# A change to a kernel

A Trainium2 kernel in raw Bass. Each change is traced through the code before it is run; then its result is given, and at the end why.

## The inputs

From the reference program:

~~~python
kernel_name = 'mk_recurrent_d1_jaxref_r4_dbd21a'
_drawn_inputs = setup_inputs
def setup_inputs(seed: int=0):
    np.random.seed(seed)
    _w = jnp.asarray
    def _L0_attn_setup():
        import jax, jax.numpy as jnp
        import numpy as np
        K_FACTOR = 0.5
        key = jax.random.key(seed)
        k1, k2, k3, k4 = jax.random.split(key, 4)
        B, S, H, I = (1, 512, 1024, 2752)
        x = jax.random.normal(k1, (B, S, H), dtype=jnp.float32)
        w_gate = jax.random.normal(k2, (I, H), dtype=jnp.float32) * 0.02
        w_up = jax.random.normal(k3, (I, H), dtype=jnp.float32) * 0.02
        w_down = jax.random.normal(k4, (H, I), dtype=jnp.float32) * 0.02
        return {'x': x, 'w_gate': w_gate, 'w_up': w_up, 'w_down': w_down}
    _L0_attn_in = _L0_attn_setup()
    def _L0_ffn_setup():
        import jax, jax.numpy as jnp
        import numpy as np
        D = 1024
        F = 2752
        B, S = (4, 512)
        key = jax.random.key(seed)
        k_x, k_g, k_u, k_d = jax.random.split(key, 4)
        scale = 0.02
        return {'x': jax.random.normal(k_x, (B, S, D), dtype=jnp.float32), 'W_gate': jax.random.normal(k_g, (F, D), dtype=jnp.float32) * scale, 'W_up': jax.random.normal(k_u, (F, D), dtype=jnp.float32) * scale, 'W_down': jax.random.normal(k_d, (D, F), dtype=jnp.float32) * scale}
    _L0_ffn_in = _L0_ffn_setup()
    _d = {'L0_attn_x': _L0_attn_in['x'], 'L0_attn_w_gate': _L0_attn_in['w_gate'], 'L0_attn_w_up': _L0_attn_in['w_up'], 'L0_attn_w_down': _L0_attn_in['w_down'], 'L0_ffn_W_gate': _L0_ffn_in['W_gate'], 'L0_ffn_W_up': _L0_ffn_in['W_up'], 'L0_ffn_W_down': _L0_ffn_in['W_down']}
    _x0 = _d['L0_attn_x']
    _d['L0_attn_x'] = jax.random.normal(jax.random.fold_in(jax.random.key(seed), 1), (4, 512, 1024), dtype=_x0.dtype)
    del _x0
    return _d
def setup_inputs(seed=0):
    import zlib
    import numpy as np
    out = dict(_drawn_inputs(seed))
    spreads = {}
    factors = {}
    for name, (base, spread) in spreads.items():
        noise = np.random.default_rng([zlib.crc32(name.encode()), seed]).standard_normal(out[name].shape)
        drawn = base * np.exp(spread * noise) if base else spread * noise
        out[name] = jnp.asarray(drawn.astype(out[name].dtype))
    for name, factor in factors.items():
        out[name] = (out[name] * factor).astype(out[name].dtype)
    return out
~~~

## The kernel

This version passes the check below. Parts that the changes do not touch are left out, as marked.

~~~python
from contextlib import ExitStack
import concourse.bass as bass
from concourse import mybir
F32 = mybir.dt.float32
F32R = mybir.dt.float32r
U32 = mybir.dt.uint32
I16 = mybir.dt.int16
BF16 = mybir.dt.bfloat16
ALU = mybir.AluOpType
ACT = mybir.ActivationFunctionType
P = 128
TOKENS = 2048
H = 1024
I = 2752
K_ZERO = int(0.5 * I)
EPS = 1e-5
TB = 512
# ... lines 18 to 32 stand in the diff
ROUNDS = 31
THREES = 5
BITS_B = NJ + THREES
BITS_D = ROUNDS - BITS_B
DVE_ROWS = 2
ACT_ROWS = NT - DVE_ROWS
# ... lines 39 to 48 stand in the diff
    names = iter(range(100))
    with ExitStack() as ctx:
        place = [base]
        def at(name, words_shape, dt, offset):
            return nc.alloc_sbuf_tensor_at(name, [P, *words_shape], dt, offset=offset)
        def take(nbytes):
            got = place[0]
            place[0] += -(-nbytes // 32) * 32
            assert place[0] <= nc.sbuf_usable_end, place[0]
            return got
        def sem(name):
            return ctx.enter_context(nc.semaphore(name))
        xn_at = take(2 * KC * TB * 4)
        xnT = at("xnT", [2, KC, TB], F32R, xn_at)
        hid_ring = at("hid_ring", [RING, 2, TB], F32R, xn_at)
        key_buf = at("key_buf", [NJ * TB], F32, take(NJ * TB * 4))
# ... lines 65 to 71 stand in the diff
        x_res = hid_buf[:, NT * H:2 * NT * H].rearrange("p (t h) -> p t h", t=NT)
        ring_at = take(RING * 2 * H * 4)
        w_hi = [at(f"w_hi{q}", [H], F32R, ring_at + q * 8 * H) for q in range(RING)]
        w_lo = [at(f"w_lo{q}", [H], F32R, ring_at + q * 8 * H + 4 * H) for q in range(RING)]
        w_raw = [at(f"w_raw{q}", [H], F32, ring_at + q * 8 * H + 4 * H) for q in range(RING)]
        ranks = at("ranks", [I], I16, take(2 * I))
        signs = at("signs", [I], BF16, take(2 * I))
        ident = at("ident", [P], F32, take(4 * P))
        def small(name, shape, dt=F32):
# ... lines 81 to 95 left out
        limits = small("limits", [NT])
# ... lines 97 to 100 left out
        ps = ctx.enter_context(nc.psum_tensor("ps", [P, 8, TB], F32))
        landed = [sem(f"landed{q}") for q in range(RING)]
# ... lines 103 to 109 stand in the diff
        xn_turned = sem("xn_turned")
        xn_hi = sem("xn_hi")
        xn_ready = sem("xn_ready")
        a_mm = sem("a_mm")
        a_silu = sem("a_silu")
        a_prod = sem("a_prod")
        a_free = sem("a_free")
        b_silu = sem("b_silu")
        b_free = sem("b_free")
        hid_hi = sem("hid_hi")
        hid_lo = sem("hid_lo")
# ... lines 121 to 124 left out
        ha_odd = sem("ha_odd")
        ad_mm = sem("ad_mm")
        ad_free = sem("ad_free")
        out_ready = sem("out_ready")
        stored = sem("stored")
        sel_init = sem("sel_init")
        sel_step = sem("sel_step")
        cand_ready = sem("cand_ready")
# ... lines 133 to 140 left out
        consts = sem("consts")
        hid_used = tiles_done
        block = ctx.enter_context(nc.Block())
# ... lines 144 to 177 stand in the diff
                pe.wait_ge(lo_ready, n + 1)
            def down(b, m, j, q, hid_n, mm, order=range(NT), bank_free=None):
                weights(b * TILES + m)
                pe.wait_ge(hid_lo, hid_n + 1)
                s = q[1]
                q = q[0]
                last = j == NJ - 1
                for t in order:
                    for semaphore, value in bank_free(t) if bank_free else ():
# ... lines 187 to 192 stand in the diff
                    for half in range(2):
                        pe.matmul(ps[:, 2 * t + half, :], hi, w_lo[q][:, half * TB:(half + 1) * TB],
# ... lines 195 to 203 stand in the diff
                pe.wait_ge(xn_normed, b * NT + NT)
                for k in range(KC):
                    pe.wait_ge(ad_free, b * NT + (k // 2 + 1))
# ... lines 207 to 251 stand in the diff
                with pe.Fori(1, LOOP4) as i:
                    for r in range(RING):
                        down(b, i * RING + (BD0 + r), None, (r, r), b * (2 * NJ) + i * RING + r, bd_mm)
                for j in range(LOOP4 * RING, NJ):
                    down(b, BD0 + j, j, (j % RING, j % RING), b * (2 * NJ) + j, bd_mm)
                pe.wait_ge(masked, b * NT + NT)
# ... lines 258 to 267 stand in the diff
                    return [(ha_even, b * (NJ // 2) + turns), (ha_odd, b * (NJ // 2) + turns)]
                down(b, AD0, 0, (2, 0), b * (2 * NJ) + NJ, ad_mm, order=(3, 0, 1, 2), bank_free=after_turn)
                for j in range(1, RING):
                    down(b, AD0 + j, j, ((j + 2) % RING, j % RING), b * (2 * NJ) + (NJ + j), ad_mm)
                with pe.Fori(1, LOOP4) as i:
                    for r in range(RING):
                        down(b, i * RING + (AD0 + r), None, ((r + 2) % RING, r), b * (2 * NJ) + i * RING + (NJ + r), ad_mm)
                for j in range(LOOP4 * RING, NJ):
# ... lines 276 to 286 stand in the diff
                    if t > DVE_ROWS:
                        act.wait_ge(act_counted, n * ACT_ROWS + (t - DVE_ROWS))
                    act.activation(signs[:, :], keys[:, t, :], ACT.Sign, bias=cand_f[:, t:t + 1], scale=-1.0,
                                   accum_out=counts[:, t:t + 1]).then_inc(act_counted, 1)
# ... lines 291 to 340 stand in the diff
                        hid_split((r + 3) % RING, hid_b[:, bass.ds(i * RING + (r + 3), 1), :].rearrange("p o n -> p (o n)"))
# ... lines 342 to 351 stand in the diff
                            act.wait_ge(found_ready, b + 1)
                        act.wait_ge(signs_used, b * NT + (t + 1))
                        act.activation(signs[:, :], keys[:, t, :], ACT.Sign, bias=found_f[:, t:t + 1], scale=-1.0,
                                       accum_out=sign_sum[:, t:t + 1]).then_inc(signed, 1)
                for t in range(NT):
                    if t < NT - 1:
                        act.wait_ge(bd_mm, b * (NT - 1) + (t + 1))
                    else:
                        act.wait_ge(tiles_done, b * TILES + (AD0 + RING))
# ... lines 361 to 367 stand in the diff
                        hid_split(c, hid_a[:, c, :])
                act.wait_ge(ha_even, b * (NJ // 2) + NJ // 2)
# ... lines 370 to 420 stand in the diff
            dve.sem_inc(signs_used, 1)
            dve.wait_ge(consts, 2)
            NORM_STEPS = 4 + 9
            def norm(n):
                done = [0]
                def step(ins):
# ... lines 427 to 434 stand in the diff
                dve.memset(var[:, :], EPS)
                for t in range(NT):
                    ins = dve.bn_aggr(mean_var[:, t, :], stats[:, t, :, :])
                step(ins)
                step(dve.tensor_tensor(var[:, :], mean_var[:, :, 1], var[:, :], ALU.add))
                step(dve.tensor_scalar(rstd[:, :].bitcast(U32), var[:, :].bitcast(U32), -0.5, float(0x5F3759DF), ALU.mult, ALU.add))
                for _ in range(3):
                    step(dve.scalar_tensor_tensor(out=newton[:, :], in0=rstd[:, :], scalar=-0.5, in1=var[:, :], op0=ALU.mult, op1=ALU.mult))
# ... lines 443 to 445 left out
                for t in range(NT):
                    dve.tensor_scalar(prods[:, t, 0:H], prods[:, t, 0:H], mean_var[:, t, 0:1], rstd[:, t:t + 1],
                                      ALU.subtract, ALU.mult).then_inc(xn_normed, 1)
            ROUND_STEPS = DVE_ROWS + 3
            def search_round(n):
                for t in range(DVE_ROWS):
                    if t > 0:
                        dve.wait_ge(sel_step, n * ROUND_STEPS + t)
                    dve.tensor_scalar(ranks[:, :], keys[:, t, :], cand_f[:, t:t + 1], 0.0, ALU.is_lt, ALU.add,
                                      accum_out=counts[:, t:t + 1]).then_inc(sel_step, 1)
                base = n * ROUND_STEPS
                dve.wait_ge(sel_step, base + DVE_ROWS)
                dve.wait_ge(act_counted, n * ACT_ROWS + ACT_ROWS)
                dve.tensor_tensor(accept[:, :], counts[:, :], limits[:, :], ALU.is_le).then_inc(sel_step, 1)
                dve.wait_ge(sel_step, base + (DVE_ROWS + 1))
                dve.tensor_scalar(bit[:, :], bit[:, :], 1, None, ALU.logical_shift_right).then_inc(sel_step, 1)
# ... lines 462 to 498 stand in the diff
                with dve.Fori(0, SEARCH4) as i:
                    for r in range(RING):
                        hid_lo_part((r + 3) % RING, hid_b[:, bass.ds(i * RING + (r + 3), 1), :].rearrange("p o n -> p (o n)"),
                                    b * (2 * NJ) + i * RING + (r + 3))
                        if r % 2 == 0:
                            dve.wait_ge(cand_ready, b * (ROUNDS + 1) + i * 2 + (BITS_B + r // 2 + 1))
                            search_round(b * ROUNDS + i * 2 + (BITS_B + r // 2))
                CHECK_STEPS = ACT_ROWS + 2
                def check_found():
                    dve.tensor_tensor(cand[:, :], found[:, :], ones[:, :], ALU.add).then_inc(chk_step, 1)
                    dve.wait_ge(chk_step, b * CHECK_STEPS + 1)
                    for t in range(DVE_ROWS, NT):
                        dve.tensor_scalar(ranks[:, :], keys[:, t, :], cand_f[:, t:t + 1], 0.0, ALU.is_lt, ALU.add,
                                          accum_out=counts[:, t:t + 1]).then_inc(chk_step, 1)
                        dve.wait_ge(chk_step, b * CHECK_STEPS + (t - DVE_ROWS + 2))
                    dve.tensor_scalar(accept[:, DVE_ROWS:NT], counts[:, DVE_ROWS:NT], K_ZERO - 0.5, None, ALU.is_le).then_inc(chk_step, 1)
                    dve.wait_ge(chk_step, b * CHECK_STEPS + CHECK_STEPS)
                    dve.memset(bit[:, :], 0)
                    dve.copy_predicated(found[:, DVE_ROWS:NT], accept[:, DVE_ROWS:NT], cand[:, DVE_ROWS:NT]).then_inc(found_ready, 1)
                def mask(t):
# ... lines 519 to 526 left out
                    dve.scalar_tensor_tensor(out=need2[:, :], in0=ranks[:, I - 1:I], scalar=0.5, in1=sign_sum[:, t:t + 1],
                                             op0=ALU.mult, op1=ALU.subtract).then_inc(tie_step, 1)
                    dve.wait_ge(tie_step, base + 3)
                    if 2 * K_ZERO != I:
                        raise NotImplementedError("another share of zeros")
# ... lines 532 to 535 left out
                    dve.sem_inc(signs_used, 1)
# ... lines 537 to 543 stand in the diff
                        check_found()
                    elif j % 2 == 1 and (j - SEARCH4 * RING - 1) // 2 < NT:
                        mask((j - SEARCH4 * RING - 1) // 2)
                dve.wait_ge(masked, b * NT + NT)
                for j in range(0, NJ, 2):
                    dve.wait_ge(turned, b * NJ + (j + 1))
                    dve.tensor_copy(hid_a[:, j, :], ps[:, j % 8, :]).then_inc(ha_even, 1)
                    c = (j - EARLY - 1) // 4
                    if j > EARLY and (j - EARLY - 1) % 4 == 0 and c < AHEAD:
                        hid_lo_part(c, hid_a[:, c, :], b * (2 * NJ) + (NJ + c))
                with dve.Fori(0, LOOP4) as i:
                    for r in range(RING):
# ... lines 556 to 562 stand in the diff
                        dve.wait_ge(ad_mm, b * (NT - 1) + (t + 1))
                    else:
                        dve.wait_ge(tiles_done, b * TILES + (TILES + RING))
                    dve.wait_ge(g_ready, b * NT + (t + 1))
                    dve.tensor_tensor(silu_g[:, t, :], ps[:, 2 * t:2 * t + 2, :], silu_g[:, t, :], ALU.mult).then_inc(ad_free, 1)
def kernel(L0_attn_x, L0_attn_w_gate, L0_attn_w_up, L0_attn_w_down, L0_ffn_W_gate, L0_ffn_W_up, L0_ffn_W_down):
# ... lines 569 to 586 stand in the diff
    build(nc, *args, out)
    r = run_bass_kernel_spmd(nc, [arrays], core_ids=[0])
    return r.results[0]["out"].reshape(L0_attn_x.shape)
~~~

## The check

Each version is built for the chip and then run in the instruction-level simulator with its race detector on. The run must end, and the outputs must be finite and agree with the reference within bounds. A version can fail by a data race, a semaphore race, a deadlock, NaN or inf, wrong values, a read of memory that it has not written, or a refusal by the build. The simulator fills memory that was never written with NaN and refuses most reads of bytes that still belong to an earlier tile.

## Change 1, to the kernel above

~~~diff
--- before.py
+++ after.py
@@ -18,15 +18,18 @@
 NB = TOKENS // TB
 NT = TB // P
 KC = H // P
-SLAB = 344
+SLAB = 512
 NS = I // SLAB
+REST = I - NS * SLAB
+SLABS = NS + 1
 NJ = -(-I // P)
-IP = NJ * P
+TAIL = I - (NJ - 1) * P
 RING = 4
 AHEAD = RING - 1
-A_TILES = NS * KC
+A_TILES = NS * KC + KC // 2
 B_TILES = 2 * NJ
 TILES = A_TILES + B_TILES + 2 * NJ
+REST0 = NS * KC
 B0 = A_TILES
 BD0 = B0 + B_TILES
 AD0 = BD0 + NJ
@@ -39,10 +42,14 @@
 LOOP4 = NJ // 4 - 1
 EARLY = 9
 SEARCH4 = BITS_D // 2
-assert NS * SLAB == I and A_TILES % RING == 0 and B0 % RING == 0 and BD0 % RING == 0
-assert AD0 % RING == 2 and TILES % RING == 0 and NJ == 4 * LOOP4 + 6 and 2 * SEARCH4 == BITS_D and 4 * SEARCH4 + 1 + 2 * NT < NJ
+assert 4 * REST * 4 <= 4 * H and REST0 % RING == 0 and 2 * TAIL == P and NJ % 2 == 0 and B0 % RING == 0 and BD0 % RING == 0
+assert KC // 2 == RING and AD0 % RING == 2 and TILES % RING == 0 and NJ == 4 * LOOP4 + 6 and 2 * SEARCH4 == BITS_D and 4 * SEARCH4 + 1 + 2 * NT < NJ
 assert I % 2 == 0 and TOKENS % TB == 0
-def build(nc, x, w_a, w_b, wd_b, wd_a, out):
+def width(m):
+    if REST0 <= m < B0:
+        return 4 * REST
+    return H // 2 if BD0 - 2 <= m < BD0 else H
+def build(nc, x, w_a, w_rest, w_b, w_tail, wd_b, wd_a, out):
     x_v = x.rearrange("(b t p) h -> b p t h", t=NT, p=P)
     out_v = out.rearrange("(b t p) h -> b p t h", t=NT, p=P)
     base = -(-nc.sbuf_base // 64) * 64
@@ -65,7 +72,7 @@
         keys = key_buf[:, 0:NT * I].rearrange("p (t i) -> p t i", t=NT)
         key_bits = keys.bitcast(U32)
         hid_a = key_buf[:, :].rearrange("p (j n) -> p j n", j=NJ)
-        prods = at("prods", [NT, IP], F32, take(NT * IP * 4))
+        prods = at("prods", [NT, I], F32, take(NT * I * 4))
         hid_buf = at("hid_buf", [NJ * TB], F32, take(NJ * TB * 4))
         hid_b = hid_buf[:, :].rearrange("p (j n) -> p j n", j=NJ)
         silu_g = hid_buf[:, 0:NT * H].rearrange("p (t h) -> p t h", t=NT)
@@ -103,7 +110,7 @@
         tiles_done = sem("tiles_done")
         hi_ready = sem("hi_ready")
         lo_ready = sem("lo_ready")
-        x_landed = sem("x_landed")
+        x_landed = [sem(f"x_landed{t}") for t in range(NT)]
         xres_landed = sem("xres_landed")
         ln_step = sem("ln_step")
         xn_normed = sem("xn_normed")
@@ -144,34 +151,41 @@
         @block.sync
         def _(sp):
             sp.sem_inc(tiles_done, RING)
-            sp.dma_start(prods[:, :, 0:H], x_v[0]).then_inc(x_landed, 16)
-            def load(q, first, n, src):
-                if not first:
-                    sp.wait_ge(tiles_done, n + 1)
-                width = src.shape[-1]
-                sp.dma_start(w_raw[q][:, 0:width], src).then_inc(landed[q], 16)
+            for t in range(NT):
+                sp.dma_start(prods[:, t, 0:H], x_v[0][:, t, :]).then_inc(x_landed[t], 16)
+            def load(n, m, src):
+                q = m % RING
+                sp.wait_ge(tiles_done, n + 1)
+                sp.dma_start(w_raw[q][:, 0:width(m)], src).then_inc(landed[q], 16)
+            def tile(src, at):
+                return src[bass.ds(at, 1)].rearrange("o p n -> (o p) n")
             with sp.Fori(0, NB) as b:
-                with sp.Fori(0, A_TILES // RING) as i:
+                with sp.Fori(0, REST0 // RING) as i:
                     for q in range(RING):
-                        load(q, False, b * TILES + i * RING + q, w_a[bass.ds(i * RING + q, 1)].rearrange("o p n -> (o p) n"))
-                with sp.Fori(0, B_TILES // RING) as i:
+                        load(b * TILES + i * RING + q, q, tile(w_a, i * RING + q))
+                for m in range(REST0, B0):
+                    load(b * TILES + m, m, w_rest[m - REST0])
+                with sp.Fori(0, B_TILES // RING - 1) as i:
                     for q in range(RING):
-                        load(q, False, b * TILES + (B0 + q) + i * RING, w_b[bass.ds(i * RING + q, 1)].rearrange("o p n -> (o p) n"))
+                        load(b * TILES + (B0 + q) + i * RING, B0 + q, tile(w_b, i * RING + q))
+                for m in range(BD0 - RING, BD0):
+                    load(b * TILES + m, m, w_b[m - B0] if m < BD0 - 2 else w_tail[m - (BD0 - 2)])
                 with sp.Fori(0, NJ // RING) as i:
                     for q in range(RING):
-                        load(q, False, b * TILES + (BD0 + q) + i * RING, wd_b[bass.ds(i * RING + q, 1)].rearrange("o p n -> (o p) n"))
+                        load(b * TILES + (BD0 + q) + i * RING, BD0 + q, tile(wd_b, i * RING + q))
                 for j in range(NJ // RING * RING, NJ):
-                    load(j % RING, False, b * TILES + (BD0 + j), wd_b[j])
+                    load(b * TILES + (BD0 + j), BD0 + j, wd_b[j])
                 for j in range(6):
-                    load((AD0 + j) % RING, False, b * TILES + (AD0 + j), wd_a[j])
+                    load(b * TILES + (AD0 + j), AD0 + j, wd_a[j])
                 sp.wait_ge(tiles_done, b * TILES + (AD0 + 2 + RING))
                 sp.dma_start(x_res, x_v[bass.ds(b, 1)].rearrange("o p t h -> (o p) t h")).then_inc(xres_landed, 16)
-                sp.dma_start(prods[:, :, 0:H], x_v[bass.ds((b + 1) % NB, 1)].rearrange("o p t h -> (o p) t h")).then_inc(x_landed, 16)
+                for t in range(NT):
+                    sp.dma_start(prods[:, t, 0:H], x_v[bass.ds((b + 1) % NB, 1), :, t, :].rearrange("o p h -> (o p) h")).then_inc(x_landed[t], 16)
                 with sp.Fori(0, (NJ - 6) // RING) as i:
                     for q in range(RING):
-                        load(q, False, b * TILES + (AD0 + 6 + q) + i * RING, wd_a[bass.ds(i * RING + (6 + q), 1)].rearrange("o p n -> (o p) n"))
+                        load(b * TILES + (AD0 + 6 + q) + i * RING, AD0 + 6 + q, tile(wd_a, i * RING + (6 + q)))
             for q in range(AHEAD):
-                load(q, False, NB * TILES + q, w_a[q])
+                load(NB * TILES + q, q, w_a[q])
         @block.tensor
         def _(pe):
             def weights(n):
@@ -187,6 +201,14 @@
                         pe.wait_ge(semaphore, value)
                     hi = hid_ring[:, s, 0, t * P:(t + 1) * P]
                     lo = hid_ring[:, s, 1, t * P:(t + 1) * P]
+                    if last:
+                        for part, stop in ((w_hi[q], False), (w_lo[q], True)):
+                            for half in range(2):
+                                ins = pe.matmul(ps[:, 2 * t + half, :], hi, part[:, half * TB:(half + 1) * TB],
+                                                start=False, stop=stop)
+                        if t < NT - 1:
+                            ins.then_inc(mm, 1)
+                        continue
                     for half in range(2):
                         pe.matmul(ps[:, 2 * t + half, :], hi, w_hi[q][:, half * TB:(half + 1) * TB],
                                   start=(j == 0), stop=False)
@@ -195,9 +217,7 @@
                                   start=False, stop=False)
                     for half in range(2):
                         ins = pe.matmul(ps[:, 2 * t + half, :], lo, w_hi[q][:, half * TB:(half + 1) * TB],
-                                        start=False, stop=last)
-                    if last and t < NT - 1:
-                        ins.then_inc(mm, 1)
+                                        start=False, stop=False)
                 ins.then_inc(tiles_done, 1)
             pe.wait_ge(ident_ready, 2)
             with pe.Fori(0, NB) as b:
@@ -207,45 +227,65 @@
                     for t in range(NT):
                         ins = pe.transpose(ps[:, k, t * P:(t + 1) * P], prods[:, t, k * P:(k + 1) * P], ident[:, :])
                     ins.then_inc(xn_turned, 1)
+                def a_products(k, q, gate, up, n, first_of_slab):
+                    wide = gate.stop - gate.start
+                    first, last = k == 0, k == KC - 1
+                    for t in range(NT):
+                        if first:
+                            pe.wait_ge(a_free, first_of_slab + (t + 1))
+                            pe.wait_ge(xn_ready, b * KC + (2 * t + 2))
+                        hi = xnT[:, 0, k, t * P:(t + 1) * P]
+                        lo = xnT[:, 1, k, t * P:(t + 1) * P]
+                        pe.matmul(ps[:, 2 * t, 0:wide], hi, w_hi[q][:, gate], start=first, stop=False)
+                        pe.matmul(ps[:, 2 * t, 0:wide], hi, w_lo[q][:, gate], start=False, stop=False)
+                        pe.matmul(ps[:, 2 * t + 1, 0:wide], hi, w_hi[q][:, up], start=first, stop=False)
+                        pe.matmul(ps[:, 2 * t + 1, 0:wide], hi, w_lo[q][:, up], start=False, stop=False)
+                        pe.matmul(ps[:, 2 * t, 0:wide], lo, w_hi[q][:, gate], start=False, stop=last)
+                        ins = pe.matmul(ps[:, 2 * t + 1, 0:wide], lo, w_hi[q][:, up], start=False, stop=last)
+                        if last and t < NT - 1:
+                            ins.then_inc(a_mm, 1)
+                    return ins
                 with pe.Fori(0, NS) as s:
                     for k in range(KC):
-                        q = k % RING
-                        weights(b * TILES + s * KC + k)
-                        for t in range(NT):
-                            if k == 0:
-                                pe.wait_ge(a_free, b * (NS * NT) + s * NT + (t + 1))
-                                pe.wait_ge(xn_ready, b * KC + (2 * t + 2))
-                            hi = xnT[:, 0, k, t * P:(t + 1) * P]
-                            lo = xnT[:, 1, k, t * P:(t + 1) * P]
-                            gate, up = slice(0, SLAB), slice(SLAB, 2 * SLAB)
-                            first, last = k == 0, k == KC - 1
-                            pe.matmul(ps[:, 2 * t, 0:SLAB], hi, w_hi[q][:, gate], start=first, stop=False)
-                            pe.matmul(ps[:, 2 * t, 0:SLAB], hi, w_lo[q][:, gate], start=False, stop=False)
-                            pe.matmul(ps[:, 2 * t + 1, 0:SLAB], hi, w_hi[q][:, up], start=first, stop=False)
-                            pe.matmul(ps[:, 2 * t + 1, 0:SLAB], hi, w_lo[q][:, up], start=False, stop=False)
-                            pe.matmul(ps[:, 2 * t, 0:SLAB], lo, w_hi[q][:, gate], start=False, stop=last)
-                            ins = pe.matmul(ps[:, 2 * t + 1, 0:SLAB], lo, w_hi[q][:, up], start=False, stop=last)
-                            if last and t < NT - 1:
-                                ins.then_inc(a_mm, 1)
+                        n = b * TILES + s * KC + k
+                        weights(n)
+                        a_products(k, k % RING, slice(0, SLAB), slice(SLAB, 2 * SLAB), n,
+                                   b * (SLABS * NT) + s * NT).then_inc(tiles_done, 1)
+                for k in range(KC):
+                    n = b * TILES + (REST0 + k // 2)
+                    if k % 2 == 0:
+                        weights(n)
+                    at_col = k % 2 * 2 * REST
+                    ins = a_products(k, k // 2 % RING, slice(at_col, at_col + REST), slice(at_col + REST, at_col + 2 * REST), n,
+                                     b * (SLABS * NT) + NS * NT)
+                    if k % 2 == 1:
                         ins.then_inc(tiles_done, 1)
-                with pe.Fori(0, NJ // 2) as i:
+                def b_tile(q, bank, chunks, first, last):
+                    for n, k in enumerate(chunks):
+                        hi = w_hi[q][:, n * P:(n + 1) * P]
+                        lo = w_lo[q][:, n * P:(n + 1) * P]
+                        pe.matmul(ps[:, bank, :], hi, xnT[:, 0, k, :], start=(first and n == 0), stop=False)
+                        pe.matmul(ps[:, bank, :], hi, xnT[:, 1, k, :], start=False, stop=False)
+                        ins = pe.matmul(ps[:, bank, :], lo, xnT[:, 0, k, :], start=False, stop=(last and k == KC - 1))
+                    ins.then_inc(tiles_done, 1)
+                def b_chunk(i, c):
+                    pe.wait_ge(b_free, b * NJ + i * 2 + (c + 1))
+                    pe.wait_ge(a_free, b * (SLABS * NT) + (SLABS * NT + c + 1))
+                    for u in range(2):
+                        weights(b * TILES + i * RING + (B0 + 2 * c + u))
+                        if not isinstance(i, int) or c == 0:
+                            b_tile(2 * c + u, 2 * c + u, range(KC), True, True)
+                        else:
+                            b_tile(2 * c + u, 2 * c, range(u * KC // 2, (u + 1) * KC // 2), u == 0, u == 1)
+                with pe.Fori(0, NJ // 2 - 1) as i:
                     for c in range(2):
-                        pe.wait_ge(b_free, b * NJ + i * 2 + (c + 1))
-                        pe.wait_ge(a_free, b * (NS * NT) + (NS * NT + c + 1))
-                        for u in range(2):
-                            q = 2 * c + u
-                            weights(b * TILES + i * RING + (B0 + q))
-                            for k in range(KC):
-                                hi = w_hi[q][:, k * P:(k + 1) * P]
-                                lo = w_lo[q][:, k * P:(k + 1) * P]
-                                pe.matmul(ps[:, q, :], hi, xnT[:, 0, k, :], start=(k == 0), stop=False)
-                                pe.matmul(ps[:, q, :], hi, xnT[:, 1, k, :], start=False, stop=False)
-                                ins = pe.matmul(ps[:, q, :], lo, xnT[:, 0, k, :], start=False, stop=(k == KC - 1))
-                            ins.then_inc(tiles_done, 1)
+                        b_chunk(i, c)
+                for c in range(2):
+                    b_chunk(NJ // 2 - 1, c)
                 def after_b(t):
                     if t < 2:
                         return [(b_free, b * NJ + (NJ + t + 1))]
-                    return [(a_free, b * (NS * NT) + (NS * NT + t + 1))]
+                    return [(a_free, b * (SLABS * NT) + (SLABS * NT + t + 1))]
                 down(b, BD0, 0, (0, 0), b * (2 * NJ), bd_mm, order=(2, 3, 0, 1), bank_free=after_b)
                 for j in range(1, RING):
                     down(b, BD0 + j, j, (j % RING, j % RING), b * (2 * NJ) + j, bd_mm)
@@ -258,10 +298,13 @@
                 for j in range(NJ):
                     if j < 8:
                         pe.wait_ge(g_ready, b * NT + (j // 2 + 1))
-                    else:
+                    elif j < NJ - 1:
                         pe.wait_ge((ha_even, ha_odd)[j % 2], b * (NJ // 2) + (j - 8) // 2 + 1)
+                    if j == NJ - 2:
+                        pe.wait_ge(ha_odd, b * (NJ // 2) + (j - 7) // 2 + 1)
+                    rows = P if j < NJ - 1 else TAIL
                     for t in range(NT):
-                        ins = pe.transpose(ps[:, j % 8, t * P:(t + 1) * P], prods[:, t, j * P:(j + 1) * P], ident[:, :])
+                        ins = pe.transpose(ps[0:rows, j % 8, t * P:(t + 1) * P], prods[:, t, j * P:j * P + rows], ident[:, :])
                     ins.then_inc(turned, 1)
                 def after_turn(t):
                     turns = (NJ - 1 - 2 * t) // 8 * 4 + t + 1
@@ -276,11 +319,12 @@
                     down(b, AD0 + j, j, ((j + 2) % RING, j % RING), b * (2 * NJ) + (NJ + j), ad_mm)
         @block.scalar
         def _(act):
-            def hi(q, turn, width):
+            def hi(turn, m):
+                q, w = m % RING, width(m % TILES)
                 act.wait_ge(landed[q], turn * 16 + 16)
-                act.activation(w_hi[q][:, 0:width], w_raw[q][:, 0:width], ACT.Copy).then_inc(hi_ready, 1)
-            def hid_split(dst, src):
-                act.activation(hid_ring[:, dst, 0, :], src, ACT.Copy).then_inc(hid_hi, 1)
+                act.activation(w_hi[q][:, 0:w], w_raw[q][:, 0:w], ACT.Copy).then_inc(hi_ready, 1)
+            def hid_split(dst, src, rows=P):
+                act.activation(hid_ring[0:rows, dst, 0, :], src[0:rows], ACT.Copy).then_inc(hid_hi, 1)
             def count(n, extra):
                 act.wait_ge(cand_ready, n + extra + 1)
                 for t in range(DVE_ROWS, NT):
@@ -291,50 +335,64 @@
             act.wait_ge(consts, 1)
             act.activation(need2[:, :], need2[:, :], ACT.Silu)
             for q in range(AHEAD):
-                hi(q, 0, 2 * SLAB)
+                hi(0, q)
             with act.Fori(0, NB) as b:
                 turn = b * (TILES // RING)
                 for k in range(KC):
                     act.wait_ge(xn_turned, b * KC + (k + 1))
                     act.activation(xnT[:, 0, k, :], ps[:, k, :], ACT.Copy).then_inc(xn_hi, 1)
-                def silu_a(s, t):
+                def silu_a(s, t, wide, last_tile):
                     if t < NT - 1:
-                        act.wait_ge(a_mm, b * (NS * (NT - 1)) + s * (NT - 1) + (t + 1))
+                        act.wait_ge(a_mm, b * (SLABS * (NT - 1)) + s * (NT - 1) + (t + 1))
                     else:
-                        act.wait_ge(tiles_done, b * TILES + s * KC + (KC + RING))
-                    act.activation(keys[:, t, bass.ds(s * SLAB, SLAB)], ps[:, 2 * t, 0:SLAB], ACT.Silu).then_inc(a_silu, 1)
+                        act.wait_ge(tiles_done, last_tile + 1 + RING)
+                    act.activation(keys[:, t, bass.ds(s * SLAB, wide)], ps[:, 2 * t, 0:wide], ACT.Silu).then_inc(a_silu, 1)
                 with act.Fori(0, NS - 1) as s:
                     for k in range(AHEAD, KC + AHEAD):
                         if k == KC + AHEAD - 1:
                             for t in range(NT):
-                                silu_a(s, t)
-                        hi(k % RING, turn + s * (KC // RING) + k // RING, 2 * SLAB)
-                for k in range(AHEAD, KC + AHEAD):
-                    if k == KC + AHEAD - 1:
+                                silu_a(s, t, SLAB, b * TILES + s * KC + (KC - 1))
+                        hi(turn + s * (KC // RING) + k // RING, k)
+                for m in range(REST0 - KC + AHEAD, B0 + AHEAD):
+                    if m == REST0 + AHEAD - 1:
                         for t in range(NT):
-                            silu_a(NS - 1, t)
-                    hi(k % RING, turn + ((NS - 1) * KC + k) // RING, 2 * SLAB if k < KC else H)
-                act.wait_ge(stored, b * 16 + 16)
-                for first, end, rounds in ((0, THREES, 3), (THREES, NJ // 2, 2)):
+                            silu_a(NS - 1, t, SLAB, b * TILES + (REST0 - 1))
+                    if m == B0 + AHEAD - 1:
+                        for t in range(NT):
+                            silu_a(NS, t, REST, b * TILES + (B0 - 1))
+                    hi(turn + m // RING, m)
+                act.wait_ge(stored, b * (16 * NT) + 16)
+                def b_silu_chunk(i, c, rows, tiles):
+                    act.wait_ge(tiles_done, b * TILES + i * RING + (B0 + tiles + RING))
+                    dst = hid_b[0:rows, bass.ds(i * 2 + c, 1), :].rearrange("p o n -> p (o n)")
+                    act.activation(dst, ps[0:rows, 2 * c, :], ACT.Silu).then_inc(b_silu, 1)
+                for first, end, rounds in ((0, THREES, 3), (THREES, NJ // 2 - 2, 2)):
                     with act.Fori(first, end) as i:
                         n = b * ROUNDS + i * rounds + first * (3 - rounds)
                         for c in range(2):
                             m = B0 + 2 * c
-                            hi((m + 3) % RING, turn + i + (m + 3) // RING, H)
-                            act.wait_ge(tiles_done, b * TILES + i * RING + (m + 1 + RING))
-                            act.activation(hid_b[:, bass.ds(i * 2 + c, 1), :].rearrange("p o n -> p (o n)"), ps[:, 2 * c, :],
-                                           ACT.Silu).then_inc(b_silu, 1)
+                            hi(turn + i + (m + 3) // RING, m + 3)
+                            b_silu_chunk(i, c, P, 2 * c + 1)
                             count(n + c, b)
-                            hi((m + 4) % RING, turn + i + (m + 4) // RING, H)
+                            hi(turn + i + (m + 4) // RING, m + 4)
                         if rounds == 3:
                             count(n + 2, b)
+                for j in range(NJ - 4, NJ):
+                    i, c = j // 2, j % 2
+                    m = B0 + 2 * j
+                    hi(turn + (m + 3) // RING, m + 3)
+                    if j < NJ - 1:
+                        b_silu_chunk(i, c, P, 2 * c + 1)
+                    count(b * ROUNDS + (j + THREES), b)
+                    hi(turn + (m + 4) // RING, m + 4)
+                b_silu_chunk(NJ // 2 - 1, 1, TAIL, RING)
                 act.wait_ge(hid_used, b * TILES + (BD0 + RING))
                 for j in range(AHEAD):
                     act.wait_ge(b_free, b * NJ + (j + 3))
                     hid_split(j, hid_b[:, j, :])
                 with act.Fori(0, SEARCH4) as i:
                     for r in range(RING):
-                        hi((r + 3) % RING, turn + i + (BD0 + r + 3) // RING, H)
+                        hi(turn + i + (BD0 + r + 3) // RING, BD0 + r + 3)
                         act.wait_ge(hid_used, b * TILES + i * RING + (BD0 + r + RING))
                         if r == 0:
                             act.wait_ge(b_free, b * NJ + (NJ + 2))
@@ -342,10 +400,10 @@
                         if r % 2 == 0:
                             count(b * ROUNDS + i * 2 + (BITS_B + r // 2), b)
                 for j in range(SEARCH4 * RING, NJ):
-                    hi((j + 3) % RING, turn + (BD0 + j + 3) // RING, H)
+                    hi(turn + (BD0 + j + 3) // RING, BD0 + j + 3)
                     if j + AHEAD < NJ:
                         act.wait_ge(hid_used, b * TILES + (BD0 + j + RING))
-                        hid_split((j + 3) % RING, hid_b[:, j + AHEAD, :])
+                        hid_split((j + 3) % RING, hid_b[:, j + AHEAD, :], P if j + AHEAD < NJ - 1 else TAIL)
                     t = (j - SEARCH4 * RING - 1) // 2
                     if j % 2 == 1 and t < NT:
                         if t == 0:
@@ -361,7 +419,8 @@
                     act.activation(silu_g[:, t, :], ps[:, 2 * t:2 * t + 2, :], ACT.Silu).then_inc(g_ready, 1)
                 for j in range(1, NJ, 2):
                     act.wait_ge(turned, b * NJ + (j + 1))
-                    act.activation(hid_a[:, j, :], ps[:, j % 8, :], ACT.Copy).then_inc(ha_odd, 1)
+                    rows = P if j < NJ - 1 else TAIL
+                    act.activation(hid_a[0:rows, j, :], ps[0:rows, j % 8, :], ACT.Copy).then_inc(ha_odd, 1)
                     c = (j - EARLY) // 4
                     if j >= EARLY and (j - EARLY) % 4 == 0 and c < AHEAD:
                         act.wait_ge((ha_even, ha_odd)[c % 2], b * (NJ // 2) + (c // 2 + 1))
@@ -370,51 +429,52 @@
                 act.wait_ge(ha_odd, b * (NJ // 2) + NJ // 2)
                 with act.Fori(0, LOOP4) as i:
                     for r in range(RING):
-                        hi((AD0 + r + 3) % RING, turn + i + (AD0 + r + 3) // RING, H)
+                        hi(turn + i + (AD0 + r + 3) // RING, AD0 + r + 3)
                         act.wait_ge(hid_used, b * TILES + i * RING + (AD0 + r + RING))
                         hid_split((r + 3) % RING, hid_a[:, bass.ds(i * RING + (r + 3), 1), :].rearrange("p o n -> p (o n)"))
                 for j in range(LOOP4 * RING, NJ):
-                    hi((AD0 + j + 3) % RING, turn + (AD0 + j + 3) // RING, H if j + AHEAD < NJ else 2 * SLAB)
+                    hi(turn + (AD0 + j + 3) // RING, AD0 + j + 3)
                     if j + AHEAD < NJ:
                         act.wait_ge(hid_used, b * TILES + (AD0 + j + RING))
-                        hid_split((j + 3) % RING, hid_a[:, j + AHEAD, :])
+                        hid_split((j + 3) % RING, hid_a[:, j + AHEAD, :], P if j + AHEAD < NJ - 1 else TAIL)
         @block.gpsimd
         def _(pool):
             pool.memset(ident[:, :], 0.0).then_inc(ident_ready, 1)
             pool.wait_ge(ident_ready, 1)
             pool.affine_select(out=ident[:, :], in_=ident[:, :], compare_op=ALU.not_equal, fill=1.0, base=0,
                                pattern=[[-1, P]], channel_multiplier=1).then_inc(ident_ready, 1)
-            def lo(q, n, width):
+            def lo(n, m):
+                q, w = m % RING, width(m % TILES)
                 pool.wait_ge(hi_ready, n + 1)
-                pool.tensor_tensor(w_lo[q][:, 0:width], w_raw[q][:, 0:width], w_hi[q][:, 0:width].bitcast(F32),
+                pool.tensor_tensor(w_lo[q][:, 0:w], w_raw[q][:, 0:w], w_hi[q][:, 0:w].bitcast(F32),
                                    ALU.subtract).then_inc(lo_ready, 1)
             pool.dma_start(x_res[:, 0, 0:8], x_v[0][:, 0, 0:8]).then_inc(stored, 16)
             for q in range(AHEAD):
-                lo(q, q, 2 * SLAB)
+                lo(q, q)
             with pool.Fori(0, NB) as b:
-                lo(AHEAD, b * TILES + AHEAD, 2 * SLAB)
-                with pool.Fori(1, A_TILES // RING) as i:
-                    for q in range(RING):
-                        lo(q, b * TILES + i * RING + q, 2 * SLAB)
-                with pool.Fori(B0 // RING, TILES // RING) as i:
-                    for q in range(RING):
-                        lo(q, b * TILES + i * RING + q, H)
+                lo(b * TILES + AHEAD, AHEAD)
+                for first, end in ((RING, REST0), (B0, BD0 - RING), (BD0, TILES)):
+                    with pool.Fori(first // RING, end // RING) as i:
+                        for q in range(RING):
+                            lo(b * TILES + i * RING + q, first + q)
+                    if end < TILES:
+                        for m in range(end, end + RING):
+                            lo(b * TILES + m, m)
                 for q in range(AHEAD):
-                    lo(q, b * TILES + (TILES + q), 2 * SLAB)
+                    lo(b * TILES + (TILES + q), q)
                 pool.wait_ge(xres_landed, b * 16 + 16)
                 for t in range(NT):
                     pool.wait_ge(ad_free, b * NT + (NT + t + 1))
                     pool.tensor_tensor(x_res[:, t, :], x_res[:, t, :], silu_g[:, t, :], ALU.add).then_inc(out_ready, 1)
-                pool.wait_ge(out_ready, b * NT + NT)
-                pool.dma_start(out_v[bass.ds(b, 1)].rearrange("o p t h -> (o p) t h"), x_res).then_inc(stored, 16)
-            pool.wait_ge(stored, 16 * NB + 16)
+                    pool.wait_ge(out_ready, b * NT + (t + 1))
+                    pool.dma_start(out_v[bass.ds(b, 1), :, t, :].rearrange("o p h -> (o p) h"), x_res[:, t, :]).then_inc(stored, 16)
+            pool.wait_ge(stored, 16 * NT * NB + 16)
         @block.vector
         def _(dve):
             dve.memset(need2[:, :], 0.0).then_inc(consts, 1)
             dve.memset(ones[:, :], 1)
             dve.memset(limits[:, 0:DVE_ROWS], K_ZERO - 0.5)
-            dve.memset(limits[:, DVE_ROWS:NT], 2 * K_ZERO - I - 0.5)
-            dve.memset(prods[:, :, I:IP], 0.0).then_inc(consts, 1)
+            dve.memset(limits[:, DVE_ROWS:NT], 2 * K_ZERO - I - 0.5).then_inc(consts, 1)
             dve.sem_inc(a_free, NT)
             dve.sem_inc(b_free, 2)
             dve.sem_inc(ad_free, NT)
@@ -427,8 +487,8 @@
                     done[0] += 1
                     ins.then_inc(ln_step, 1)
                     dve.wait_ge(ln_step, n * NORM_STEPS + done[0])
-                dve.wait_ge(x_landed, n * 16 + 16)
-                for t in range(NT):
+                for t in range(NT):
+                    dve.wait_ge(x_landed[t], n * 16 + 16)
                     for h in range(2):
                         ins = dve.bn_stats(stats[:, t, h, :], prods[:, t, h * TB:(h + 1) * TB])
                 step(ins)
@@ -462,37 +522,50 @@
                 dve.copy_predicated(found[:, :], accept[:, :], cand[:, :]).then_inc(sel_step, 1)
                 dve.wait_ge(sel_step, base + ROUND_STEPS)
                 dve.tensor_tensor(cand[:, :], found[:, :], bit[:, :], ALU.bitwise_or).then_inc(cand_ready, 1)
-            def hid_lo_part(s, src, n):
+            def hid_lo_part(s, src, n, last=False):
                 dve.wait_ge(hid_hi, n + 1)
-                dve.tensor_tensor(hid_ring[:, s, 1, :], src, hid_ring[:, s, 0, :].bitcast(F32), ALU.subtract).then_inc(hid_lo, 1)
+                if last:
+                    dve.tensor_tensor(hid_ring[TAIL:P, s, 0, :], src[0:TAIL], hid_ring[0:TAIL, s, 0, :].bitcast(F32),
+                                      ALU.subtract).then_inc(hid_lo, 1)
+                else:
+                    dve.tensor_tensor(hid_ring[:, s, 1, :], src, hid_ring[:, s, 0, :].bitcast(F32), ALU.subtract).then_inc(hid_lo, 1)
             norm(0)
             with dve.Fori(0, NB) as b:
                 for k in range(KC):
                     dve.wait_ge(xn_hi, b * KC + (k + 1))
                     dve.tensor_tensor(xnT[:, 1, k, :], ps[:, k, :], xnT[:, 0, k, :].bitcast(F32), ALU.subtract).then_inc(xn_ready, 1)
+                def prod_keys(s, t, wide):
+                    dve.wait_ge(a_silu, b * (SLABS * NT) + s * NT + (t + 1))
+                    cols = bass.ds(s * SLAB, wide)
+                    dve.tensor_tensor(prods[:, t, cols], ps[:, 2 * t + 1, 0:wide], keys[:, t, cols], ALU.mult).then_inc(a_free, 1)
+                    dve.tensor_scalar(key_bits[:, t, cols], key_bits[:, t, cols], 0x7FFFFFFF, None, ALU.bitwise_and).then_inc(a_prod, 1)
                 with dve.Fori(0, NS) as s:
                     for t in range(NT):
-                        n = b * (NS * NT) + s * NT + t
-                        dve.wait_ge(a_silu, n + 1)
-                        cols = bass.ds(s * SLAB, SLAB)
-                        dve.tensor_tensor(prods[:, t, cols], ps[:, 2 * t + 1, 0:SLAB], keys[:, t, cols], ALU.mult).then_inc(a_free, 1)
-                        dve.tensor_scalar(key_bits[:, t, cols], key_bits[:, t, cols], 0x7FFFFFFF, None, ALU.bitwise_and).then_inc(a_prod, 1)
+                        prod_keys(s, t, SLAB)
+                for t in range(NT):
+                    prod_keys(NS, t, REST)
                 dve.memset(found[:, :], 0).then_inc(sel_init, 1)
                 dve.memset(bit[:, :], 1 << (ROUNDS - 1)).then_inc(sel_init, 1)
                 dve.wait_ge(sel_init, b * 2 + 2)
-                dve.wait_ge(a_prod, b * (NS * NT) + NS * NT)
+                dve.wait_ge(a_prod, b * (SLABS * NT) + SLABS * NT)
                 dve.tensor_copy(cand[:, :], bit[:, :]).then_inc(cand_ready, 1)
-                for first, end, rounds in ((0, THREES, 3), (THREES, NJ // 2, 2)):
-                  with dve.Fori(first, end) as i:
-                    n = i * rounds + first * (3 - rounds)
-                    for c in range(2):
-                        for r in range(c, c + 1 if c == 0 else rounds):
-                            dve.wait_ge(cand_ready, b * (ROUNDS + 1) + n + (r + 1))
-                            search_round(b * ROUNDS + n + r)
-                        dve.wait_ge(b_silu, b * NJ + i * 2 + (c + 1))
-                        dve.wait_ge(tiles_done, b * TILES + i * RING + (B0 + 2 * c + 2 + RING))
-                        chunk = hid_b[:, bass.ds(i * 2 + c, 1), :].rearrange("p o n -> p (o n)")
+                def rounds_and_chunk(i, c, rounds, n):
+                    for r in range(c, c + 1 if c == 0 else rounds):
+                        dve.wait_ge(cand_ready, b * (ROUNDS + 1) + n + (r + 1))
+                        search_round(b * ROUNDS + n + r)
+                    dve.wait_ge(b_silu, b * NJ + i * 2 + (c + 1))
+                    dve.wait_ge(tiles_done, b * TILES + i * RING + (B0 + 2 * c + 2 + RING))
+                    chunk = hid_b[:, bass.ds(i * 2 + c, 1), :].rearrange("p o n -> p (o n)")
+                    if not isinstance(i, int) or c == 0:
                         dve.tensor_tensor(chunk, ps[:, 2 * c + 1, :], chunk, ALU.mult).then_inc(b_free, 1)
+                    else:
+                        dve.tensor_tensor(chunk[0:TAIL], ps[TAIL:P, 2 * c, :], chunk[0:TAIL], ALU.mult).then_inc(b_free, 1)
+                for first, end, rounds in ((0, THREES, 3), (THREES, NJ // 2 - 1, 2)):
+                    with dve.Fori(first, end) as i:
+                        for c in range(2):
+                            rounds_and_chunk(i, c, rounds, i * rounds + first * (3 - rounds))
+                for c in range(2):
+                    rounds_and_chunk(NJ // 2 - 1, c, 2, NJ - 2 + THREES)
                 dve.wait_ge(b_free, b * NJ + (NJ + 2))
                 for j in range(AHEAD):
                     hid_lo_part(j, hid_b[:, j, :], b * (2 * NJ) + j)
@@ -537,7 +610,7 @@
                     dve.tensor_tensor(prods[:, t, 0:I], prods[:, t, 0:I], ranks[:, :], ALU.mult).then_inc(masked, 1)
                 for j in range(SEARCH4 * RING, NJ):
                     if j + AHEAD < NJ:
-                        hid_lo_part((j + 3) % RING, hid_b[:, j + AHEAD, :], b * (2 * NJ) + (j + AHEAD))
+                        hid_lo_part((j + 3) % RING, hid_b[:, j + AHEAD, :], b * (2 * NJ) + (j + AHEAD), j + AHEAD == NJ - 1)
                     if j == SEARCH4 * RING:
                         dve.wait_ge(cand_ready, b * (ROUNDS + 1) + (ROUNDS + 1))
                         dve.memset(accept[:, :], 0)
@@ -556,7 +629,7 @@
                         hid_lo_part((r + 3) % RING, hid_a[:, bass.ds(i * RING + (r + 3), 1), :].rearrange("p o n -> p (o n)"),
                                     b * (2 * NJ) + i * RING + (NJ + r + 3))
                 for j in range(LOOP4 * RING, NJ - AHEAD):
-                    hid_lo_part((j + 3) % RING, hid_a[:, j + AHEAD, :], b * (2 * NJ) + (NJ + j + AHEAD))
+                    hid_lo_part((j + 3) % RING, hid_a[:, j + AHEAD, :], b * (2 * NJ) + (NJ + j + AHEAD), j + AHEAD == NJ - 1)
                 norm(b + 1)
                 for t in range(NT):
                     if t < NT - 1:
@@ -569,18 +642,22 @@
     import numpy as np
     import concourse.bacc as bacc
     from concourse.bass_utils import run_bass_kernel_spmd
-    def padded(w, rows):
-        full = np.zeros((rows, w.shape[1]), w.dtype)
-        full[:w.shape[0]] = w
-        return full
     x = np.ascontiguousarray(np.asarray(L0_attn_x).reshape(TOKENS, H))
-    parts = [np.asarray(w).reshape(NS, SLAB, KC, P).transpose(0, 2, 3, 1) for w in (L0_attn_w_gate, L0_attn_w_up)]
-    w_a = np.ascontiguousarray(np.concatenate(parts, axis=3)).reshape(A_TILES, P, 2 * SLAB)
-    parts = [padded(np.asarray(w), IP).reshape(NJ, P, KC, P).transpose(0, 3, 2, 1) for w in (L0_ffn_W_gate, L0_ffn_W_up)]
-    w_b = np.ascontiguousarray(np.stack(parts, axis=1)).reshape(B_TILES, P, H)
-    wd_b = padded(np.ascontiguousarray(np.asarray(L0_ffn_W_down).T), IP).reshape(NJ, P, H)
-    wd_a = padded(np.ascontiguousarray(np.asarray(L0_attn_w_down).T), IP).reshape(NJ, P, H)
-    arrays = {"x": x, "w_a": w_a, "w_b": w_b, "wd_b": wd_b, "wd_a": wd_a}
+    gate_up = [np.asarray(w) for w in (L0_attn_w_gate, L0_attn_w_up)]
+    whole = [w[:NS * SLAB].reshape(NS, SLAB, KC, P).transpose(0, 2, 3, 1) for w in gate_up]
+    w_a = np.ascontiguousarray(np.concatenate(whole, axis=3)).reshape(REST0, P, 2 * SLAB)
+    rest = [w[NS * SLAB:].reshape(REST, KC // 2, 2, P).transpose(1, 3, 2, 0) for w in gate_up]
+    w_rest = np.ascontiguousarray(np.stack(rest, axis=3)).reshape(KC // 2, P, 4 * REST)
+    gate_up = [np.asarray(w) for w in (L0_ffn_W_gate, L0_ffn_W_up)]
+    whole = [w[:(NJ - 1) * P].reshape(NJ - 1, P, KC, P).transpose(0, 3, 2, 1) for w in gate_up]
+    w_b = np.ascontiguousarray(np.stack(whole, axis=1)).reshape(B_TILES - 2, P, H)
+    tail = [w[(NJ - 1) * P:].reshape(TAIL, 2, KC // 2, P).transpose(1, 3, 2, 0) for w in gate_up]
+    w_tail = np.ascontiguousarray(np.stack(tail, axis=3)).reshape(2, P, H // 2)
+    def down(w):
+        by_feature = np.asarray(w).T
+        return np.ascontiguousarray(np.concatenate([by_feature, by_feature[-TAIL:]])).reshape(NJ, P, H)
+    arrays = {"x": x, "w_a": w_a, "w_rest": w_rest, "w_b": w_b, "w_tail": w_tail,
+              "wd_b": down(L0_ffn_W_down), "wd_a": down(L0_attn_w_down)}
     nc = bacc.Bacc("TRN2", target_bir_lowering=False, num_devices=1)
     args = [nc.dram_tensor(name, a.shape, mybir.dt.from_np(a.dtype), kind="ExternalInput").ap() for name, a in arrays.items()]
     out = nc.dram_tensor("out", (TOKENS, H), F32, kind="ExternalOutput").ap()
~~~

### Trace

1. Hunks in order.
- Constants: SLAB=512, NS=5, REST=192, SLABS=6, TAIL=64, A_TILES=44, REST0=40, B0=44, BD0=88, AD0=110, TILES=132.
- `width(m)`: 768 for 40..43, 512 for 86..87, else 1024; new asserts and inputs.
- `prods` shrinks to [4, 2752].
- `x_landed` becomes four semaphores.
- SP: slot `m % RING`, narrow tiles, `x` loaded per t.
- `down` (two hunks): own branch for j=21.
- PE: `a_products`, rest slab, `b_tile` with a tail in bank 2.
- PE turns: waits for j=20, 21; 64 rows at j=21.
- ACT: `hi(turn, m)`, `silu_a`, `stored` wait, peeled chunks, `rows`.
- Pool: `lo` ranges, four stores on `stored`.
- DVE: padding memset removed, per-t waits, tail operands, SLABS counts.
- Host layouts.

2. Asserts. 3072 ≤ 4096; 40, 44, 88 and 132 divide by 4; 110 % 4 = 2; 4·4+6 = 22; BITS_D=4, SEARCH4=2, 17 < 22. All hold, and SBUF use shrinks.

3. Do the three weight streams name the same tiles?
- SP: 0..39; 40..43 from `w_rest`; `Fori(0, 10)` gives 44..83 from `w_b[0..39]`; 84, 85 from `w_b[40]`, `w_b[41]` (42 entries); 86, 87 from `w_tail`; 88..109; 110..115; 116..131 with slot (116+q) % 4 = q.
- ACT: 0..2; `Fori(0, 4)` gives 8s+k = 3..34; `range(35, 47)`; i=0..8 gives 47..82; peeled j=18..21 give 83/84, 85/86, 87/88, 89/90; later 91 onward, ending 129..134 with `width(m % TILES)`.
- Pool: 3; 4..39; 40..43; `Fori(11, 21)` 44..83; 84..87; `Fori(22, 33)` 88..131; 132..134.
Each slot gets 33 loads a block, matching `turn = b * (TILES // RING)`. Tiles 40..43 and 86..87 lie in unrolled code on all three engines, so the widths agree. PE reads columns below 768 of rest tiles and 4·128 = 512 of tail tiles, all written.

4. Rest slab. `w_rest` is (4, P, 2, 2, 192): column `k % 2 * 384` is gate, +192 is up, as `at_col` reads; slot `k // 2` equals (40 + k//2) % 4. `tiles_done` rises at odd k only, four times. `a_free` starts at 4; at k=0 PE waits 20+t+1, which is slab 4's product for t. `a_mm` rises 3 a slab, 18 a block, as `SLABS * (NT - 1)` counts. `silu_a` at t=3 waits 39+1+4 = 44 and 43+1+4 = 48, exactly tiles 39 and 43 done.
Can ACT block itself? Slab 4's silu stands before `hi(42)`; `hi(41)` needs only tile 37 done. The rest silu stands before `hi(46)`; `hi(45)` needs tile 41 done, whose inputs precede it. No cycle. Columns 2560..2751 complete `keys` and `prods`.

5. Banks entering B. `a_free` ≥ 24+c+1 is the rest slab's product for t=c, the reader of bank 2c+1, which follows the silu of bank 2c through `a_silu`. `after_b` covers t=2, 3 with 27, 28 and t=0, 1 with `b_free` 23, 24, chunks 20 and 21.

6. Tail chunk 21. `b_chunk(10, 1)` waits `b_free` ≥ 22, chunk 19, the last user of banks 2 and 3. Tile 86 (slot 2) runs k=0..3 with start at n=0; tile 87 (slot 3) runs k=4..7 with stop at k=7, both into bank 2. `w_tail` is (2, P, 4, 2, 64), so each 128-column block is gate then up: partitions 0..63 gate, 64..127 up. Does ACT read too early? `b_silu_chunk(10, 1, TAIL, RING)` waits 40+44+4+4 = 92, tile 87 done. It stands after `hi(90)`, which needs tile 86 done, reachable from chunk 19. DVE's round 26 needs ACT's `count(21+5)`, issued before that silu; DVE then waits `b_silu` ≥ 22 and `tiles_done` ≥ 92, so the bank's two readers are ordered. Round numbers: DVE's peeled n=25 gives 25, 26; the next is BITS_B=27.

7. Operands of the new DVE instructions. `tensor_tensor(chunk[0:TAIL], ps[TAIL:P, 2, :], chunk[0:TAIL])` has one PSUM and one SBUF input. The Trainium skill, "VectorE: DVE Perf Modes", states that the start-partition refusal compares the SBUF inputs with each other; here there is one. The `last` form has both SBUF inputs at partition 0 and its output at 64. The Trainium skill, "DVE: scalar operands, raw-bit mode, write accounting and state across instructions", counts engine channels from a start partition and names 64–127 as a range; on an output starting elsewhere than the inputs the Trainium skill does not say. All starts are quadrant boundaries. This stays a residual build risk, not a shown fault.

8. `down` at j=21, slot 21 % 4 = 1. ACT writes `hid_ring[0:64, 1, 0]` after `hid_used` (tile j=17 done, the slot's last reader); DVE writes `[64:128, 1, 0]` after `hid_hi`; PE waits `hid_lo`. All 128 partitions of `hi` are fresh, and `lo` is not read in this branch. Host `down` appends rows 2688..2751 again (2816 = 22·128), so the two passes give (hi+lo)·(w_hi+w_lo). Index 21 is reached only in unrolled code: the register loops of `hid_split` and `hid_lo_part` end at 10 (`hid_b`) and 18 (`hid_a`). So rows 64..127 of chunk 21 are never read. `mm` rises for t<3 and the t=3 instruction carries `tiles_done`.

9. Turns. j=21 drops its own wait; is bank 5 free? Its last reader is ACT's copy j=13, the 7th `ha_odd`. At j=20 PE waits `ha_odd` ≥ 13//2+1 = 7 and `ha_even` ≥ 7 (j=12, bank 4). Closed. The source 2688..2751 is inside `prods`, so the removed padding is not read. `after_turn(2)` gives 17//8·4+3 = 11, covering the j=21 copy before bank 5 is rewritten.

10. `stored`. The Trainium skill, "DMA: Bandwidth & Descriptors", warns that DMAs sharing a semaphore can fill a partial wait. ACT waits 16, 80, 144, 208: the opening DMA plus all four stores of every earlier block. Block b's own stores depend on ACT's later work, so no other increment can meet these. The final wait is 16·16+16 = 272. Each store follows `out_ready` ≥ 4b+t+1, its own add.

11. `x_landed[t]` gets one DMA at a time: 16 at start, +16 a block; `norm(4)` waits 80 = five loads. The prefetch follows `tiles_done` ≥ 116, tile 111 done, after PE's transposes of `prods`. `consts` still reaches 2: the increment moved to the `limits` memset, and the removed memset carried no wait. Lines 519–535 of `mask` are partly left out and untouched.

12. Weighing. Counts, widths, banks and layouts agree on every engine, and no fault was found. The riskiest new access is DVE's write to `hid_ring[64:128, s, 0]`, closed by `dve.wait_ge(hid_hi, n + 1)` before it and `pe.wait_ge(hid_lo, hid_n + 1)` after it. A build refusal of the shifted partitions is the remaining possibility. The version is expected to pass.

Verdict before the run: it passes the check (chance of passing: 82 in 100).

### Result

The version passed the check.

## Why change 1 passed

A near version read memory that it had not written, or went out of bounds:

~~~text
RuntimeError: Attempt to read data for sbuf tensor w_raw2_64 (id: 21) accessed memory that's potentially conflicting with
  - w_lo2_60 (line 60, 
~~~

From that version to this one:

~~~diff
--- before.py
+++ after.py
@@ -367,5 +367,5 @@
                     dst = hid_b[0:rows, bass.ds(i * 2 + c, 1), :].rearrange("p o n -> p (o n)")
                     act.activation(dst, ps[0:rows, 2 * c, :], ACT.Silu).then_inc(b_silu, 1)
-                for first, end, rounds in ((0, THREES, 3), (THREES, NJ // 2 - 1, 2)):
+                for first, end, rounds in ((0, THREES, 3), (THREES, NJ // 2 - 2, 2)):
                     with act.Fori(first, end) as i:
                         n = b * ROUNDS + i * rounds + first * (3 - rounds)
@@ -378,13 +378,13 @@
                         if rounds == 3:
                             count(n + 2, b)
-                i = NJ // 2 - 1
-                for c in range(2):
-                    m = BD0 - RING + 2 * c
+                for j in range(NJ - 4, NJ):
+                    i, c = j // 2, j % 2
+                    m = B0 + 2 * j
                     hi(turn + (m + 3) // RING, m + 3)
-                    if c == 0:
-                        b_silu_chunk(i, c, P, 1)
-                    count(b * ROUNDS + (i * 2 + THREES + c), b)
+                    if j < NJ - 1:
+                        b_silu_chunk(i, c, P, 2 * c + 1)
+                    count(b * ROUNDS + (j + THREES), b)
                     hi(turn + (m + 4) // RING, m + 4)
-                b_silu_chunk(i, 1, TAIL, RING)
+                b_silu_chunk(NJ // 2 - 1, 1, TAIL, RING)
                 act.wait_ge(hid_used, b * TILES + (BD0 + RING))
                 for j in range(AHEAD):
~~~

The weakest place is the copy width in ACT's `hi`. `width(m)` is evaluated in Python, so inside a `Fori` it sees only the static `m`, and `w_raw[q]` and `w_lo[q]` share one address. The rule, from the code and the message: `hi` may read only the columns the tile's DMA has just written; the rest of the slot still holds Pool's earlier `w_lo`.

The tail tiles 86 and 87 load 512 columns. In the near version the loop ran to `NJ // 2 - 1`, so trip i=9, c=1 issued `hi(turn + i + (m + 4) // RING, m + 4)` with static m+4 = 50: slot 2, width 1024, real tile 36+50 = 86. Columns 512..1023 were still `w_lo` of tile 82, which Pool writes at width 1024 and tile 86's load does not reach. That fits the message, `w_raw2_64` against `w_lo2_60`, which does not name the instruction.

This version stops the loop at `NJ // 2 - 2` (tiles 47..82) and peels `for j in range(NJ - 4, NJ)`, giving 83..90 with true indices, so 86 and 87 copy 512 columns. Pool's loop ends at `BD0 - RING`, tile 83, and PE reads four blocks of 128. The near version's extra columns appear unused by PE; its effect on a chip is not run.

The trace in hindsight. Step 3 decided it: ACT's loop covers 47..82, and tiles 40..43 and 86..87 fall in unrolled code on SP, ACT and Pool, the property the near version lacked. The result settles step 7's doubt for the build: an output starting at partition 64 with inputs at 0, and a PSUM input at 64, were accepted; on a chip this is not run. Step 8 named the `hid_hi` and `hid_lo` waits without recounting them, and step 11 left the omitted lines of `mask` untraced.

To carry over. When some tiles of a ring become narrower and the width comes from a Python function of the tile index, list the real tile numbers each register loop reaches, lookahead included, on every engine that reads the slot, and check that the narrow tiles fall in unrolled code.
